# A change to a kernel

A Trainium2 kernel in raw Bass. Each change is traced through the code before it is run; then its result is given, and at the end why.

## The inputs

From the reference program:

~~~python
kernel_name = 'mk_xattn_seq_d1_seqx_r2_80a393'
~~~

The reference program's inputs, by name, type and shape:

~~~text
x: float32 [16, 512, 512]
ctx_1024: float32 [16, 512, 512]
L0_xattn_Wq: float32 [512, 512]
L0_xattn_bq: float32 [512]
L0_xattn_Wk: float32 [512, 512]
L0_xattn_bk: float32 [512]
L0_xattn_Wv: float32 [512, 512]
L0_xattn_bv: float32 [512]
L0_xattn_Wo: float32 [512, 512]
L0_xattn_bo: float32 [512]
L0_xattn_ln1_g: float32 [512]
L0_xattn_ln1_b: float32 [512]
L0_xattn_W1: float32 [512, 2048]
L0_xattn_b1: float32 [2048]
L0_xattn_W2: float32 [2048, 512]
L0_xattn_b2: float32 [512]
L0_xattn_ln2_g: float32 [512]
L0_xattn_ln2_b: float32 [512]
~~~

## The kernel

This version passes the check below. Parts that the changes do not touch are left out, as marked.

~~~python
import numpy as np
import concourse.bass as bass
from concourse import mybir
from contextlib import ExitStack
F32 = mybir.dt.float32
F32R = mybir.dt.float32r
BF16 = mybir.dt.bfloat16
U32 = mybir.dt.uint32
F16 = mybir.dt.float16
ALU = mybir.AluOpType
ACT = mybir.ActivationFunctionType
AX_X = mybir.AxisListType.X
P = 128
HEADS = 16
MASKED = -1e30
LN_EPS = 1e-5
PROB_BITS = 10
NORM_BOUND = 24.0
HALF_TOP = 16384.0
SUM_TOP = 8192.0
BACK = 2
class Item:
    def __init__(self, n):
        self.n, self.parity = n, n % 2
def due(window, slot, slots, items, first, span=1):
    for back in range(BACK + 1):
        k = slot + slots * back - first
        if 0 <= k < span and 0 <= window - back < items:
            yield Item(window - back), k
def after_first(steps):
    return [(item, k) for item, k in steps if item.n]
def wait_for(eng, sem, per, item, c):
    if per * item.n + c > 0:
        eng.wait_ge(sem, per * item.n + c)
def side_by_side(first, second, start, pace):
    at = 0
    for _ in first:
        at += 1
        if at > start and (at - start) % pace == 0:
            next(second)
    for _ in second:
        pass
class Bounds:
    def __init__(self, nc, stack, w1, w2, b1, g1, be1):
        def sb(name, shape, dt=F32):
            return stack.enter_context(nc.sbuf_tensor(name, shape, dt))
        def sem(name):
            return stack.enter_context(nc.semaphore(name))
        self.w1, self.w2 = (w.rearrange("r (c n) -> (r c) n", n=512) for w in (w1, w2))
        self.pairs = w2.shape[0] // (2 * P)
        self.mixed_w2 = nc.dram_tensor("mixed_w2", [P, self.pairs, 7, 256], F32, kind="Internal").ap()
        b1_cols, norm_cols = b1.shape[1], g1.shape[0] // P
        self.small_at = [(b1, slice(0, b1_cols))]
        for n, v in enumerate((g1, be1)):
            at = b1_cols + n * norm_cols
            self.small_at.append((v.rearrange("(p n) -> p n", p=P), slice(at, at + norm_cols)))
        self.b1_part, self.norm_part = slice(0, b1_cols), slice(b1_cols, b1_cols + 2 * norm_cols)
        self.small = sb("scan_small", [P, b1_cols + 2 * norm_cols])
        self.part = sb("scan_part", [P, 1])
        self.top = sb("scan_top", [P, 4])
        self.value = sb("scale_value", [P, 4])
        self.power = sb("scale_power", [P, 4])
        self.scale = sb("scale", [P, 4])
        self.evac = sb("scale_evac", [P, 4])
        self.less = sb("scale_less", [P, 1])
        self.rows = nc.dram_tensor("scan_rows", [P, 4], F32, kind="Internal").ap()
        self.cleared = sem("scan_cleared")
        self.small_loaded = sem("scan_small_loaded")
        self.seen = sem("scan_seen")
        self.mixed = sem("w2_mixed")
        self.mix_stored = sem("w2_mix_stored")
        self.kept = sem("scan_kept")
        self.spread = sem("scan_spread")
        self.gathered = sem("scan_gathered")
        self.step = sem("scale_step")
        self.ready = sem("scales_ready")
    def tiles(self, step):
        w, k = (self.w2, step) if step < self.pairs else (self.w1, step - self.pairs)
        return [w[(2 * k + n) * P:(2 * k + n + 1) * P, :] for n in (1, 0)]
    def column(self, step):
        return 1 if step < self.pairs else 0
def attention(nc, stack, xT, cT, weights, biases, ctx_rows, stored, load_first, load_vectors, bounds):
    B, D, S = xT.shape
    KT = D // P
    GROUPS = HEADS // 4
    HD = D // HEADS
    QT = S // P
    VW = 3 * HD + 2
    SLOTS = 12 * GROUPS
    SCALE = float(HD) ** -0.5
    PROB_BIAS = PROB_BITS * float(np.log(2.0))
    assert D == S == 512 and HD == 32 and B % 2 == 0 and B > BACK
    CTX_LOAD = 14
    CTX_SPLIT = 24
    X_LOAD = 28
    X_SPLIT = 37
    LIN = 32
    OUT = LIN + 4
    MAX_AT = LIN + 25
    ROW_AT = MAX_AT + 11
    ST_AT = ROW_AT + 6
    PV_AT = ST_AT + 3
    UNITS = [("v", 0), ("v", 1), ("k", 0), ("q", 0), ("v", 2), ("k", 1), ("q", 1), ("v", 3),
             ("k", 2), ("q", 2), ("k", 3), ("q", 3)]
    KQ_INDEX = {u: n for n, u in enumerate(u for u in UNITS if u[0] != "v")}
    GROUP_READY = {t: OUT + 4 * UNITS.index(("q", t)) + 1 for t in range(GROUPS)}
    FIRST_LOADS = LIN + 4 * UNITS.index(("v", QT - 1)) + 5 - SLOTS
    VECTOR_LOADS = GROUP_READY[GROUPS - 1] - SLOTS + 1
    SCAN_LOAD = 42
    SCAN_LOOK = SLOTS + 2
    MIX = SLOTS - 2
    MIX_STORE = SLOTS + 11
    SCANS = 2
    MAX_UNITS = [(0, (0, 1, 2, 3)), (1, (0, 1)), (1, (2, 3)), (2, (0,)), (2, (1,)), (2, (2,)), (2, (3,)),
                 (3, (0,)), (3, (1,)), (3, (2,)), (3, (3,))]
    NMAX = len(MAX_UNITS)
    ST_UNITS = [((0, 0),), ((1, 0), (3, 3 * P)), ((2, 0),)]
    ST_WIDTH = [4 * P, 4 * P, 2 * P]
    FIRST = ("v", "c", "k", "q")
    FIRST_SPLITS = {at: [(w, j) for j in range(KT)] for w, at in (("k", LIN + 1), ("q", LIN + 5))}
    FIRST_TURN = [("v", j // 2) if j % 2 == 0 else ("c", j // 2) for j in range(2 * KT)]
    SHARED_MOVES = 2
    NCHUNK = 2 * KT
    CONSTS = 5 + 3 + 3 + 2
    RAW = KT
    PROBS = 4
    def sem(name):
        return stack.enter_context(nc.semaphore(name))
    with ExitStack() as held:
        def sb(name, shape, dt):
            return held.enter_context(nc.sbuf_tensor(name, shape, dt))
        with ExitStack() as place:
            place.enter_context(nc.sbuf_tensor("first_at", [P, 4, KT, S], F32))
            first = place.enter_context(nc.sbuf_tensor("first", [P, len(FIRST), KT, S], F32))
        acts = {"c": sb("ctxT", [P, 2, KT, S], F32R), "x": sb("xT", [P, 2, KT, S], F32R)}
        stage = sb("stage", [P, 2, 2, 2, S], F32R)
        probs = sb("probs", [P, PROBS, S], F32)
        prob_hi = sb("prob_hi", [P, 4, S], F16)
        prob_lo = sb("prob_lo", [P, 4, S], F16)
        W = {w: sb(f"w{w}", [P, 2, KT, D], F32R) for w in "vkq"}
        raw = sb("raw", [P, RAW, D], F32)
        V = sb("V", [P, 2, QT, HEADS, VW], BF16)
        vf = sb("vf", [P, D], F32)
        heads = sb("heads", [P, GROUPS, 2, 4, S], F32R)
        maxima = sb("maxima", [P, 2, QT, 4], F32)
        negmax_parts = sb("negmax_parts", [P, 2, 4, QT], F32)
        rows = sb("rows", [P, 2, 32], F32)
        osum = sb("osum", [P, QT, HD], F32)
        onorm = sb("onorm", [P, 2, QT, 4, HD], F32)
        bias = {"k": sb("bk", [P, GROUPS], F32), "q": sb("bq", [P, GROUPS], F32)}
        identb = sb("identb", [P, P], BF16)
        mask_q = sb("mask_q", [P, S], BF16)
        mask_q0 = sb("mask_q0", [P, P], BF16)
        mask_k = sb("mask_k", [P, 2, P], BF16)
        mask_k0 = sb("mask_k0", [P, 1, P], BF16)
        lin_ps = held.enter_context(nc.psum_tensor("lin_ps", [P, 2, 512], F32))
        max_ps = held.enter_context(nc.psum_tensor("max_ps", [P, 2, 512], F32))
        st_ps = held.enter_context(nc.psum_tensor("st_ps", [P, 2, 512], F32))
        o_ps = held.enter_context(nc.psum_tensor("o_ps", [P, 2, 512], F32))
    consts = sem("consts")
    const_loaded = sem("const_loaded")
    first_rows = sem("first_rows")
    first_loaded = [sem(f"first_loaded{i}") for i in range(KT * len(FIRST))]
    raw_loaded = [sem(f"raw_loaded{i}") for i in range(RAW)]
    hi_done = sem("hi_done")
    lo_done = sem("lo_done")
    lin_step = sem("lin_step")
    kq_hi = sem("kq_hi")
    lin_out = sem("lin_out")
    v_hi = sem("v_hi")
    v_mid = sem("v_mid")
    v_lo = sem("v_lo")
    heads_loaded = [sem(f"heads_loaded{t}") for t in range(GROUPS)]
    max_done = sem("max_done")
    max_passed = sem("max_passed")
    max_read = sem("max_read")
    neg_step = sem("neg_step")
    rows_ready = sem("rows_ready")
    rows_loaded = [sem(f"rows_loaded{i}") for i in range(2)]
    st_done = sem("st_done")
    exp_done = sem("exp_done")
    pl_done = sem("pl_done")
    pv_done = sem("pv_done")
    o_step = sem("o_step")
    o_out = sem("o_out")
    def chunk_of(kind, j):
        return {"c": 3 * KT, "x": 4 * KT}[kind] + j
    firsts = {"v": W["v"], "c": acts["c"], "k": W["k"], "q": W["q"]}
    def first_tile(kind):
        return FIRST.index(kind)
    def first_split(chunks, split_chunk):
        for kind, j in chunks:
            g = first_tile(kind)
            n = FIRST_TURN.index((kind, j)) if kind in "vc" else g * KT + j
            split_chunk(n, first_loaded[g * KT + j], first[:, g, j, :], firsts[kind][:, :, j, :])
    def heads_moves(t):
        for part in range(3):
            for i in range(4):
                four = stage[32 * i:32 * i + 32, t % 2, :, :, :].rearrange("p a b n -> p (a b) n")
                pick = (four[:, 0:3:2, :], four[:, 1:3, :], four[:, 0:4:3, :])[part]
                yield heads[32 * part:32 * part + 32, t, :, i, :].bitcast(F32), pick.bitcast(F32)
    def sync(sp):
        sources = {"v": weights["v"], "c": cT[0], "k": weights["k"], "q": weights["q"]}
        for kind, j in FIRST_TURN + [(k, j) for k in "kq" for j in range(KT)]:
            g = first_tile(kind)
            sp.dma_start(first[:, g, j, :], sources[kind][j * P:(j + 1) * P, :]
                         ).then_inc(first_loaded[g * KT + j], 16)
            if (kind, j) == ("k", KT - 1):
                for w in "kq":
                    sp.dma_start(bias[w][:, :], biases[w]).then_inc(const_loaded, 16)
        for j in range(KT):
            sp.dma_start(raw[:, j, :], xT[0, j * P:(j + 1) * P, :]).then_inc(raw_loaded[j], 16)
        sp.wait_ge(consts, 1)
        sp.dma_start(ctx_rows.rearrange("(b s) d -> b s d", s=S)[:, 0, :],
                     onorm[0:B, 0, :, :, :].rearrange("p q h d -> p (q h d)")).then_inc(first_rows, 16)
        for src, at in bounds.small_at:
            sp.dma_start(bounds.small[:, at], src).then_inc(bounds.small_loaded, 16)
        def source(a, item, j):
            return a[item.n, j * P:(j + 1) * P, :]
        for window in range(B + BACK):
            for s in range(SLOTS):
                for item, _ in due(window, s, SLOTS, B, SCAN_LOAD):
                    for n, src in enumerate(bounds.tiles(item.n)):
                        wait_for(sp, lo_done, NCHUNK, item, chunk_of("x", n) + 1)
                        sp.dma_start(raw[:, n, :], src).then_inc(raw_loaded[n], 16)
                for item, _ in due(window, s, SLOTS, B, MIX_STORE):
                    if item.n < bounds.pairs:
                        blocks = raw[:, :, :].rearrange("p i (h n) -> p (i h) n", n=256)
                        wait_for(sp, bounds.mixed, 5, item, 5)
                        for at, src in ((slice(0, 2), blocks[:, 0:4:3, :]), (slice(2, 4), blocks[:, 1:3, :]),
                                        (slice(4, 7), blocks[:, 4:7, :])):
                            sp.dma_start(bounds.mixed_w2[:, item.n, at, :], src).then_inc(bounds.mix_stored, 16)
                if (window, s) == (B, SCAN_LOOK - SLOTS + 2):
                    sp.wait_ge(bounds.kept, B)
                    sp.dma_start(bounds.rows, bounds.top[:, :]).then_inc(bounds.spread, 16)
                    sp.wait_ge(bounds.spread, 16)
                    sp.dma_start(raw[:, 0, :], bounds.rows.rearrange("p c -> (p c)").rearrange("(a n) -> a n", a=1)
                                 .to_broadcast([P, 4 * P])).then_inc(bounds.gathered, 16)
                for t in range(GROUPS):
                    for item, _ in due(window, s, SLOTS, B, GROUP_READY[t]):
                        wait_for(sp, lin_out, len(UNITS), item, UNITS.index(("q", t)) + 1)
                        wait_for(sp, st_done, SLOTS, item, 12 * t + 12 - SLOTS)
                        for n, (dst, src) in enumerate(heads_moves(t)):
                            if item.n == 0 and t < SHARED_MOVES and n % 2:
                                continue
                            sp.dma_start(dst, src).then_inc(heads_loaded[t], 16)
                if (window, s) == (B, FIRST_LOADS):
                    sp.wait_ge(lin_step, SLOTS * (B - 1) + 4 * UNITS.index(("v", QT - 1)) + 4)
                    for i in range(2):
                        sp.wait_ge(stored[i], 32 * GROUPS // 2)
                    load_first(sp)
                if (window, s) == (B, VECTOR_LOADS):
                    sp.wait_ge(lin_step, SLOTS * B)
                    load_vectors(sp)
                for j in range(KT):
                    for item, _ in after_first(due(window, s, SLOTS, B, CTX_LOAD + j)):
                        src = source(cT, item, j)
                        wait_for(sp, lo_done, NCHUNK, item, chunk_of("x", j) + 1 - NCHUNK)
                        if j < SCANS:
                            wait_for(sp, bounds.seen, SCANS, item, 2)
                        if item.n <= bounds.pairs:
                            wait_for(sp, bounds.mix_stored, 48, item, 0)
                        sp.dma_start(raw[:, j, :], src).then_inc(raw_loaded[j], 16)
                    for item, _ in after_first(due(window, s, SLOTS, B, X_LOAD + 2 * j)):
                        src = source(xT, item, j)
                        wait_for(sp, lo_done, NCHUNK, item, chunk_of("c", j) + 1)
# ... lines 267 to 300 left out
                           base=0, pattern=[[-1, P]], channel_multiplier=1).then_inc(consts, 1)
        for tile, n in ((mask_k, 2), (mask_k0, 1)):
            for i in range(n):
                pool.affine_select(out=tile[:, i, :], in_=zeros, compare_op=ALU.is_gt, fill=MASKED,
                                   base=0, pattern=[[1, P]], channel_multiplier=-1).then_inc(consts, 1)
        pool.wait_ge(consts, CONSTS - 2)
        pool.memset(mask_q0[0:1, 0:1], 0.0).then_inc(consts, 1)
        pool.memset(mask_k0[0:1, :, 0:1], 0.0).then_inc(consts, 1)
        for window in range(B + BACK):
            for s in range(SLOTS):
                for item, k in due(window, s, SLOTS, B, ST_AT, SLOTS):
                    w = ST_WIDTH[k % 3]
                    wait_for(pool, exp_done, SLOTS, item, k + 1)
                    wait_for(pool, pv_done, SLOTS, item, k + 1 - 4)
                    pool.tensor_tensor(prob_lo[:, k % 4, 0:w], probs[:, k % PROBS, 0:w],
                                       prob_hi[:, k % 4, 0:w], ALU.subtract).then_inc(pl_done, 1)
                for n, (out, in0, op, in1) in enumerate(((4, 0, ALU.add, 1), (5, 2, ALU.add, 3), (6, 1, ALU.add, 2),
                                                         (0, 0, ALU.subtract, 2), (3, 3, ALU.subtract, 1))):
                    for item, _ in due(window, s, SLOTS, B, MIX + 3 * n):
                        if item.n >= bounds.pairs:
                            continue
                        block = raw[:, :, :].rearrange("p i (h n) -> p (i h) n", n=256)
                        if n == 0:
                            for i in range(SCANS):
                                wait_for(pool, raw_loaded[i], 48, item, 32)
                            wait_for(pool, lo_done, NCHUNK, item, chunk_of("x", KT - 1) + 1)
                        if n == 3:
                            wait_for(pool, bounds.seen, SCANS, item, SCANS + 2)
                        if n >= 3:
                            wait_for(pool, bounds.mixed, 5, item, 3)
                        pool.tensor_tensor(block[:, out, :], block[:, in0, :], block[:, in1, :], op
                                           ).then_inc(bounds.mixed, 1)
                yield
    def scalar(act):
        def split(item, kind, j):
            wait_for(act, raw_loaded[j], 48 if j < SCANS else 32, item, 16 if kind == "x" else 0)
            act.activation(acts[kind][:, 0, j, :], raw[:, j, :], ACT.Copy).then_inc(hi_done, 1)
        def split_first(n, loaded, src, parts):
            act.wait_ge(loaded, 16)
            act.activation(parts[:, 0, :], src, ACT.Copy).then_inc(hi_done, 1)
        first_split(FIRST_TURN, split_first)
        for window in range(B + BACK):
            for s in range(SLOTS):
                if window == 0:
                    first_split(FIRST_SPLITS.get(s, []), split_first)
                for n, (kind, t) in enumerate(UNITS):
                    if kind == "v":
                        for item, _ in due(window, s, SLOTS, B, OUT + 4 * n):
                            wait_for(act, lin_step, SLOTS, item, 4 * n + 4)
                            wait_for(act, pv_done, SLOTS, item, 1 - SLOTS)
                            act.activation(V[:, item.parity, t, :, HD:2 * HD],
                                           lin_ps[:, n % 2, :].rearrange("p (h d) -> p h d", d=HD), ACT.Copy
                                           ).then_inc(v_hi, 1)
                        for item, _ in due(window, s, SLOTS, B, OUT + 4 * n + 1):
                            wait_for(act, lin_out, len(UNITS), item, n + 1)
                            act.activation(V[:, item.parity, t, :, 2 * HD:3 * HD],
                                           vf[:, :].rearrange("p (h d) -> p h d", d=HD), ACT.Copy
                                           ).then_inc(v_mid, 1)
                    else:
                        for item, _ in due(window, s, SLOTS, B, OUT + 4 * n):
                            wait_for(act, lin_step, SLOTS, item, 4 * n + 4)
                            wait_for(act, heads_loaded[(t - 2) % GROUPS], 192, item, 192 if t > 1 else 0)
                            if item.n == 0 and (kind, t) == ("k", 0):
                                act.wait_ge(const_loaded, 32)
                            act.activation(stage[:, t % 2, "qk".index(kind), 0, :], lin_ps[:, n % 2, :],
                                           ACT.Identity, bias=bias[kind][:, t:t + 1]).then_inc(kq_hi, 1)
                for t in range(SHARED_MOVES):
                    if s + SLOTS * window == GROUP_READY[t]:
                        act.wait_ge(lin_out, UNITS.index(("q", t)) + 1)
                        for n, (dst, src) in enumerate(heads_moves(t)):
                            if n % 2:
                                act.dma_start(dst, src).then_inc(heads_loaded[t], 16)
                for j in range(KT):
                    for item, _ in after_first(due(window, s, SLOTS, B, CTX_SPLIT + 2 * j)):
                        wait_for(act, lin_step, SLOTS, item, 4 * UNITS.index(("k", 3)) + j + 1 - SLOTS)
                        split(item, "c", j)
                    for item, _ in due(window, s, SLOTS, B, X_SPLIT + 2 * j):
                        wait_for(act, lin_step, SLOTS, item, 4 * UNITS.index(("q", 3)) + j + 1 - SLOTS)
                        split(item, "x", j)
                for item, k in due(window, s, SLOTS, B, ST_AT, SLOTS):
                    w = ST_WIDTH[k % 3]
                    wait_for(act, st_done, SLOTS, item, k + 1)
                    wait_for(act, pl_done, SLOTS, item, k + 1 - PROBS)
                    wait_for(act, pv_done, SLOTS, item, k + 1 - 4)
                    act.activation(probs[:, k % PROBS, 0:w], st_ps[:, k % 2, 0:w], ACT.Exp, bias=PROB_BIAS,
                                   scale=SCALE)
                    act.activation(prob_hi[:, k % 4, 0:w], st_ps[:, k % 2, 0:w], ACT.Exp, bias=PROB_BIAS,
                                   scale=SCALE
                                   ).then_inc(exp_done, 1)
                yield
    def vector(dve):
        def split(item, kind, j):
            wait_for(dve, hi_done, NCHUNK, item, chunk_of(kind, j) + 1)
            dve.tensor_tensor(acts[kind][:, 1, j, :], raw[:, j, :], acts[kind][:, 0, j, :], ALU.subtract
                              ).then_inc(lo_done, 1)
        def split_first(n, loaded, src, parts):
            dve.wait_ge(hi_done, n + 1)
            dve.tensor_tensor(parts[:, 1, :], src, parts[:, 0, :], ALU.subtract).then_inc(lo_done, 1)
        first_split(FIRST_TURN, split_first)
        dve.memset(bounds.top[:, 0:SCANS], 0.0).then_inc(bounds.cleared, 1)
        def scales(dve):
            w1, w2, b1, norm = (bounds.top[:, n:n + 1] for n in range(4))
            value, power, scale, evac = bounds.value, bounds.power, bounds.scale, bounds.evac
            dve.wait_ge(bounds.kept, B + 1)
            dve.tensor_scalar(value[:, 0:2], bounds.top[:, 0:2], 1e-12, None, ALU.max).then_inc(bounds.step, 1)
            dve.tensor_scalar(value[:, 2:3], norm, NORM_BOUND, 1e-12, ALU.mult, ALU.max).then_inc(bounds.step, 1)
            dve.tensor_scalar(evac[:, 0:1], norm, 2.0 * D, None, ALU.mult).then_inc(bounds.step, 1)
            dve.wait_ge(bounds.step, 3)
            dve.scalar_tensor_tensor(out=value[:, 3:4], in0=w1, scalar=evac[:, 0:1], in1=b1,
                                     op0=ALU.mult, op1=ALU.add).then_inc(bounds.step, 1)
            dve.wait_ge(bounds.step, 4)
            dve.tensor_scalar(value[:, 3:4], value[:, 3:4], 1e-12, None, ALU.max).then_inc(bounds.step, 1)
            dve.wait_ge(bounds.step, 5)
            dve.tensor_scalar(power[:, :].bitcast(U32), value[:, :].bitcast(U32), 0x7F800000, None, ALU.bitwise_and
                              ).then_inc(bounds.step, 1)
            dve.wait_ge(bounds.step, 6)
            dve.reciprocal(scale[:, :], power[:, :]).then_inc(bounds.step, 1)
            dve.wait_ge(bounds.step, 7)
            dve.tensor_scalar(scale[:, 0:4:2], scale[:, 0:4:2], HALF_TOP, None, ALU.mult).then_inc(bounds.step, 1)
            dve.tensor_scalar(scale[:, 1:4:2], scale[:, 1:4:2], SUM_TOP, None, ALU.mult).then_inc(bounds.step, 1)
            dve.wait_ge(bounds.step, 9)
            dve.tensor_tensor(evac[:, 0:1], scale[:, 0:1], scale[:, 2:3], ALU.mult).then_inc(bounds.step, 1)
            dve.tensor_tensor(evac[:, 1:2], scale[:, 1:2], scale[:, 3:4], ALU.mult).then_inc(bounds.step, 1)
            dve.wait_ge(bounds.step, 11)
            dve.reciprocal(evac[:, 2:4], evac[:, 0:2]).then_inc(bounds.step, 1)
            dve.wait_ge(bounds.step, 12)
            dve.tensor_tensor(evac[:, 0:1], evac[:, 2:3], scale[:, 3:4], ALU.mult).then_inc(bounds.ready, 1)
            dve.tensor_scalar(bounds.less[:, :], evac[:, 3:4], -1.0, None, ALU.mult).then_inc(bounds.ready, 1)
        for window in range(B + BACK):
            for s in range(SLOTS):
                if window == 0:
                    first_split(FIRST_SPLITS.get(s, []), split_first)
                if (window, s) == (0, SLOTS - 1):
                    dve.wait_ge(bounds.small_loaded, 16 * len(bounds.small_at))
                    for column, at in ((2, bounds.b1_part), (3, bounds.norm_part)):
                        dve.tensor_reduce(bounds.top[:, column:column + 1], bounds.small[:, at], AX_X, ALU.max,
                                          apply_absolute_value=True).then_inc(bounds.seen, 1)
                for item, _ in due(window, s, SLOTS, B, SCAN_LOOK):
                    for n in range(SCANS):
                        wait_for(dve, raw_loaded[n], 48, item, 32)
                    wait_for(dve, bounds.kept, 1, item, 0)
                    dve.tensor_reduce(bounds.part[:, :], raw[:, 0:SCANS, :].rearrange("p i n -> p (i n)"), AX_X, ALU.max,
                                      apply_absolute_value=True).then_inc(bounds.seen, SCANS)
                    wait_for(dve, bounds.seen, SCANS, item, SCANS + 2)
                    if item.n == 0:
                        dve.wait_ge(bounds.cleared, 1)
                    top = bounds.top[:, bounds.column(item.n):bounds.column(item.n) + 1]
                    dve.tensor_tensor(top, top, bounds.part[:, :], ALU.max).then_inc(bounds.kept, 1)
                if (window, s) == (B, SCAN_LOOK - SLOTS + 10):
                    dve.wait_ge(bounds.gathered, 16)
                    dve.tensor_reduce(bounds.top[:, :], raw[:, 0, :].rearrange("p (r c) -> p c r", c=4), AX_X, ALU.max
                                      ).then_inc(bounds.kept, 1)
                    scales(dve)
                for h in range(HEADS):
                    t, i = h // 4, h % 4
                    o = o_ps[:, h % 2, 0:QT * VW].rearrange("p (q w) -> p q w", w=VW)
                    for item, _ in due(window, s, SLOTS, B, PV_AT + 3 * h + 3):
                        wait_for(dve, pv_done, SLOTS, item, 3 * h + 3)
                        wait_for(dve, o_out, HEADS, item, h)
                        dve.tensor_reduce(osum[:, :, :],
                                          o[:, :, 0:3 * HD].rearrange("p q (c d) -> p q d c", c=3),
                                          AX_X, ALU.add).then_inc(o_step, 1)
                        dve.reciprocal(o[:, :, 3 * HD], o[:, :, 3 * HD]).then_inc(o_step, 1)
                    for item, _ in due(window, s, SLOTS, B, PV_AT + 3 * h + 4):
                        wait_for(dve, o_step, 2 * HEADS, item, 2 * h + 2)
                        if i == 0:
                            wait_for(dve, stored[t % 2], 64, item, 32 * (t // 2))
                            if t == 0 and item.n == 0:
                                dve.wait_ge(first_rows, 16)
                        dve.tensor_tensor(onorm[:, t % 2, :, i, :], osum[:, :, :],
                                          o[:, :, 3 * HD].unsqueeze(2).to_broadcast([P, QT, HD]), ALU.mult
                                          ).then_inc(o_out, 1)
                for t in range(GROUPS):
                    for item, _ in due(window, s, SLOTS, B, ROW_AT + 12 * t):
                        wait_for(dve, max_read, NMAX * GROUPS, item, NMAX * (t + 1))
                        wait_for(dve, rows_ready, GROUPS, item, t)
                        by_head = maxima[:, t % 2, :, :].rearrange("p q h -> p h q")
                        hi, lo = negmax_parts[:, 0, :, :], negmax_parts[:, 1, :, :]
                        dve.tensor_scalar(hi.bitcast(F32R), by_head, -1.0, None, ALU.mult).then_inc(neg_step, 1)
                        wait_for(dve, neg_step, 2 * GROUPS, item, 2 * t + 1)
                        dve.scalar_tensor_tensor(out=lo.bitcast(F32R), in0=by_head, scalar=-1.0, in1=hi,
                                                 op0=ALU.mult, op1=ALU.subtract).then_inc(neg_step, 1)
                        wait_for(dve, neg_step, 2 * GROUPS, item, 2 * t + 2)
                        wait_for(dve, rows_loaded[t % 2], 128, item, 64 * (t // 2))
                        dve.transpose(rows[:, t % 2, :].bitcast(U32),
                                      negmax_parts[:, :, :, :].rearrange("p c h q -> p (c h q)").bitcast(U32)
                                      ).then_inc(rows_ready, 1)
                for j in range(KT):
                    for item, _ in after_first(due(window, s, SLOTS, B, CTX_SPLIT + 2 * j + 2)):
                        split(item, "c", j)
                    for item, _ in due(window, s, SLOTS, B, X_SPLIT + 2 * j + 2):
                        split(item, "x", j)
                for n, (kind, t) in enumerate(UNITS):
                    if kind == "v":
                        vr = vf[:, :].rearrange("p (h d) -> p h d", d=HD)
                        for item, _ in due(window, s, SLOTS, B, OUT + 4 * n):
                            wait_for(dve, v_hi, QT, item, t + 1)
                            wait_for(dve, v_lo, QT, item, t)
                            dve.tensor_tensor(vr, lin_ps[:, n % 2, :].rearrange("p (h d) -> p h d", d=HD),
                                              V[:, item.parity, t, :, HD:2 * HD], ALU.subtract
                                              ).then_inc(lin_out, 1)
                        for item, _ in due(window, s, SLOTS, B, OUT + 4 * n + 2):
                            wait_for(dve, v_mid, QT, item, t + 1)
                            dve.tensor_tensor(V[:, item.parity, t, :, 0:HD], vr,
                                              V[:, item.parity, t, :, 2 * HD:3 * HD], ALU.subtract
                                              ).then_inc(v_lo, 1)
                    else:
                        qk = "qk".index(kind)
                        for item, _ in due(window, s, SLOTS, B, OUT + 4 * n):
                            wait_for(dve, kq_hi, len(KQ_INDEX), item, KQ_INDEX[kind, t] + 1)
                            if item.n == 0 and (kind, t) == ("k", 0):
                                dve.wait_ge(const_loaded, 32)
                            dve.scalar_tensor_tensor(out=stage[:, t % 2, qk, 1, :], in0=lin_ps[:, n % 2, :],
                                                     scalar=bias[kind][:, t:t + 1], in1=stage[:, t % 2, qk, 0, :],
                                                     op0=ALU.add, op1=ALU.subtract).then_inc(lin_out, 1)
                for t in range(GROUPS):
                    for item, k in due(window, s, SLOTS, B, MAX_AT + 12 * t, 12):
                        if k < NMAX:
                            q, hs = MAX_UNITS[k]
                            n = NMAX * t + k
                            if k == 0:
                                wait_for(dve, rows_ready, GROUPS, item, t - 1)
                            wait_for(dve, max_done, NMAX * GROUPS, item, n + 1)
                            w = P * (q + 1)
                            scores = max_ps[:, (MAX_AT + 12 * t + k) % 2, 0:len(hs) * w]
                            scores = scores.rearrange("p (h n) -> p h n", n=w)
                            mask = mask_q[:, S - w:S] if q else mask_q0[:, :]
                            dve.sem_inc(max_passed, 1)
                            for a, h in enumerate(hs):
                                last = dve.tensor_tensor_reduce(
                                    out=scores[:, a, :], in0=scores[:, a, :], in1=mask, scale=1.0,
                                    scalar=MASKED, op0=ALU.add, op1=ALU.max, accum_out=maxima[:, t % 2, q, h:h + 1])
                            last.then_inc(max_read, 1)
                yield
    def tensor(pe):
        def scores_for_max(item, t, k):
            q, hs = MAX_UNITS[k]
            bank = (MAX_AT + 12 * t + k) % 2
            n = NMAX * t + k
            if item.n == 0 and (t, k) == (0, 0):
                pe.wait_ge(consts, CONSTS)
            if k == 0:
                wait_for(pe, heads_loaded[t], 192, item, 192)
            wait_for(pe, max_read, NMAX * GROUPS, item, (n, n - 2)[k] if k < 2 else n - 1)
            w = P * (q + 1)
            for a, i in enumerate(hs):
                last = pe.matmul(max_ps[:, bank, a * w:(a + 1) * w], heads[0:96, t, 0, i, q * P:(q + 1) * P],
                                 heads[0:96, t, 1, i, 0:w], start=(a == 0), stop=(a == len(hs) - 1),
                                 skip_group_check=True)
            last.then_inc(max_done, 1)
        def linear(window, s):
            for n, (kind, t) in enumerate(UNITS):
                a = acts["x" if kind == "q" else "c"]
                for item, j in due(window, s, SLOTS, B, LIN + 4 * n, 4):
                    first = item.n == 0
                    if n == 0 and first:
                        pe.wait_ge(lo_done, FIRST_TURN.index(("c", j)) + 1)
                    elif n in (0, UNITS.index(("q", 0))):
                        wait_for(pe, lo_done, NCHUNK, item, chunk_of("cx"[n > 0], j) + 1)
                    elif first and (kind, t) == ("k", 0) and j == 0:
                        pe.wait_ge(lo_done, 3 * KT)
                    if j == 0:
                        wait_for(pe, lin_out, len(UNITS), item, n - 1)
                    for m, (aw, aa) in enumerate(((0, 0), (0, 1), (1, 0))):
                        if kind == "v":
                            last = pe.matmul(lin_ps[:, n % 2, :], a[:, aw, j, t * P:(t + 1) * P],
                                             W[kind][:, aa, j, :], start=(j == 0 and m == 0),
# ... lines 568 to 573 left out
        def maximum_scores(window, s):
            for t in range(GROUPS):
                for item, k in due(window, s, SLOTS, B, MAX_AT + 12 * t, 12):
                    if k < NMAX:
                        scores_for_max(item, t, k)
# ... lines 579 to 611 left out
        def masks(window, s, opens):
            for item, k in due(window, s, SLOTS, B, ST_AT, SLOTS):
                unit = ST_UNITS[k % 3]
                tiles = st_ps[:, k % 2, :].rearrange("p (c n) -> p c n", n=P)[:, 0:KT:unit[-1][1] // P or KT, :]
                if opens:
                    wait_for(pe, exp_done, SLOTS, item, k + 1 - 2)
                last = pe.matmul(tiles, identb[:, :], mask_k[:, 0:len(unit), :] if k % 3 else mask_k0[:, :, :],
                                 start=opens, stop=not opens, skip_group_check=True)
                if not opens:
                    last.then_inc(st_done, 1)
        for window in range(B + BACK):
# ... lines 623 to 647 left out
    programs.o_read = (o_out, HEADS * B)
    return programs
class Programs:
    def __init__(self, sync, gpsimd, scalar, vector, tensor):
        self.sync, self.gpsimd, self.scalar, self.vector, self.tensor = sync, gpsimd, scalar, vector, tensor
FRONT_VECTORS = ("bo", "g1", "be1")
BACK_VECTORS = ("b2", "g2", "be2")
class Early:
    def __init__(self, nc, stack, d):
        self.FIRST, self.RAW, self.U = 4, 6, 2
        with ExitStack() as place:
            def sb(name, shape, dt=F32):
                return place.enter_context(nc.sbuf_tensor(name, shape, dt))
# ... lines 661 to 666 left out
        self.stored = [stack.enter_context(nc.semaphore(f"stored{i}")) for i in range(2)]
        self.raw_loaded = [stack.enter_context(nc.semaphore(f"w_loaded{i}")) for i in range(self.RAW)]
        self.o_loaded = [stack.enter_context(nc.semaphore(f"o_loaded{u}")) for u in range(self.U)]
        self.x_loaded = stack.enter_context(nc.semaphore("x_loaded"))
        self.columns_loaded = stack.enter_context(nc.semaphore("columns_loaded"))
        self.front_loaded = stack.enter_context(nc.semaphore("front_loaded"))
        self.back_loaded = stack.enter_context(nc.semaphore("back_loaded"))
    def load_blocks(self, sp, u, rows, loaded):
        for b in range(P // 32):
            src = rows.rearrange("(a t) (j b f) -> b t j a f", t=32, f=32, b=P // 32)[b]
            dst = self.o_in[32 * b:32 * b + 32, u, :].rearrange("t (j a f) -> t j a f", f=32, a=P // 32)
            sp.dma_start(dst, src).then_inc(loaded[u], 16)
    def load_tokens(self, sp, ctx_rows, x):
        for u in range(self.U):
            self.load_blocks(sp, u, ctx_rows[u * P:(u + 1) * P, :], self.o_loaded)
        sp.dma_start(self.x_in[:, :, :], x.rearrange("(u p) n -> p u n", p=P)).then_inc(self.x_loaded, 16)
    def load_first(self, sp, ctx_rows, x, wo, columns):
        T = self.U * P
        for n in range(self.FIRST):
            sp.dma_start(self.raw[:, n, :], wo[n * P:(n + 1) * P, :]).then_inc(self.raw_loaded[n], 16)
        self.load_tokens(sp, ctx_rows[0:T, :], x[0:T, :])
        for tile, src in columns:
            sp.dma_start(tile[:, :], src).then_inc(self.columns_loaded, 16)
    def load_vectors(self, sp, vectors):
        for names, loaded in ((FRONT_VECTORS, self.front_loaded), (BACK_VECTORS, self.back_loaded)):
            for v in names:
                src = vectors[v].rearrange("(a n) -> a n", a=1)
                sp.dma_start(self.vec[v][:, :], src.to_broadcast([P, src.shape[1]])).then_inc(loaded, 16)
def feed(nc, stack, ctx_rows, x, wo, w1, w2, b1c, bvc, early, out, bounds, before):
    N, D = x.shape
    FF = w1.shape[1]
    KT, FT = D // P, FF // P
    U = early.U
    T = U * P
    CHUNKS = N // T
    SLOTS = FT
    assert early.FIRST == KT
    assert D == 512 and FT == 16 and N % T == 0 and CHUNKS % 2 == 0 and CHUNKS > BACK
    LOAD = 0
    ADD_BO = 2
    OTR = 2
    PROJ = 5
    RES = 6
# ... lines 710 to 716 left out
    STORE = RES2 + 9
    W1Q = FF // 512
    RAW = early.RAW
    PAIRS = FT // 2
    PRODUCTS = 7
    HALVES = ((0, 1, 2, 3), (4, 5, 6))
    HS = 4
    HF = 3
    def sem(name):
        return stack.enter_context(nc.semaphore(name))
# ... lines 727 to 729 left out
    x1_rows = nc.dram_tensor("x1_rows", [T, D], F32, kind="Internal").ap()
    with ExitStack() as held:
        def sb(name, shape, dt=F32):
            return held.enter_context(nc.sbuf_tensor(name, shape, dt))
        def skip(name, nbytes):
            sb(name, [P, nbytes], mybir.dt.uint8)
# ... lines 736 to 759 left out
        front = held.enter_context(nc.psum_tensor("front", [P, 2, 512], F32))
        h_ps = held.enter_context(nc.psum_tensor("h_ps", [P, 2, 512], F32))
        acc = held.enter_context(nc.psum_tensor("acc", [P, 4, 512], F32))
# ... lines 763 to 807 left out
    def w1_chunks(f):
        return KT + order.index(("w1", 4 * (f // (FT // W1Q)) + KT - 1)) + 1
    def w2_chunks(p):
        return KT + order.index(("w2", (PRODUCTS * (p + 1) - 1) // 2)) + 1
    def heads_group(n):
        last = 2 * n + 1
        end = 13824 + 7168 * (last // PRODUCTS) + 512 * (PRODUCTS + last % PRODUCTS + 1)
        return min((end - 1) // 16384, 4)
    def split_slot(n):
        return n if n < KT else PROJ + (n - KT) * 2 // 3
    def raw_slot(n):
        k = n % RAW
        return raw[:, k, :] if k < early.FIRST else more_raw[:, k - early.FIRST, :]
    def part_of(n, part):
        if n >= KT and order[n - KT][0] == "w2":
            return chunks[n][1][part]
        return chunks[n][1][:, part, :]
    def raw_of(n):
        if n >= KT and order[n - KT][0] == "w2":
            return raw_slot(n).rearrange("p (h n) -> p h n", h=2)
        return raw_slot(n)
    def weights_due(window, slot, behind=0):
        if window <= BACK:
            return [n for n in range(len(chunks)) if split_slot(n) + behind == slot + SLOTS * window]
        return []
    LNS = 2 * U + 4
    scale_w1, scale_w2, scale_x1, scale_h = (bounds.scale[:, n:n + 1] for n in range(4))
# ... lines 835 to 837 left out
    BV_AT = PROJ - 1
    bv_parts = turned[:, 1, :, :, 0:P]
    def sync(sp):
        def token_rows(a, item):
            return a[item.n * T:(item.n + 1) * T, :]
        for window in range(CHUNKS + BACK):
            for s in range(SLOTS):
                for item, _ in after_first(due(window, s, SLOTS, CHUNKS, LOAD)):
                    src_o, src_x = token_rows(ctx_rows, item), token_rows(x, item)
                    wait_for(sp, x1_turned, U, item, 0)
# ... lines 848 to 875 left out
    def gpsimd(pool):
        for window in range(CHUNKS + BACK):
            for s in range(SLOTS):
                for u in range(U):
                    if (window, s) == (0, BV_AT + 2 + u):
                        pool.wait_ge(x_loaded, 16)
                        pool.wait_ge(bo_step, 3)
                        pool.tensor_tensor(x_in[:, u, :], x_in[:, u, :], (vec["bo"] if u else bo_row0)[:, :], ALU.add
                                           ).then_inc(bo_added, 1)
                    for item, _ in after_first(due(window, s, SLOTS, CHUNKS, ADD_BO + u)):
                        wait_for(pool, x_loaded, 16, item, 16)
                        added = vec["bo"] if u or item.parity else bo_row0
# ... lines 888 to 906 left out
        def root(norm, item):
            wait_for(act, ln_var[norm], 1, item, 1)
            act.activation(sd[:, norm, :], ve[:, norm, :], ACT.Sqrt).then_inc(ln_sd[norm], 1)
        for window in range(CHUNKS + BACK):
# ... lines 911 to 974 left out
        def statistics(norm, item, u, tile):
            dve.bn_stats(stats[:, norm, u, :], tile).then_inc(ln_step[norm], 1)
        def variance(norm, item, tiles):
            wait_for(dve, ln_step[norm], LNS, item, U)
            dve.tensor_copy(gate[:, norm, :], stats[:, norm, 0, 0:1]).then_inc(ln_step[norm], 1)
            for u in range(U):
                dve.bn_aggr(mv[:, norm, u, :], stats[:, norm, u, :]).then_inc(ln_step[norm], 1)
            wait_for(dve, ln_step[norm], LNS, item, 2 * U + 1)
            dve.tensor_scalar(ve[:, norm, :], mv[:, norm, :, 1], LN_EPS, None, ALU.add).then_inc(ln_var[norm], 1)
            for u, tile in enumerate(tiles):
                dve.scalar_tensor_tensor(out=tile, in0=tile, scalar=mv[:, norm, u, 0:1],
                                         in1=vec[f"g{norm + 1}"][:, :], op0=ALU.subtract, op1=ALU.mult
                                         ).then_inc(ln_scaled[norm], 1)
# ... lines 988 to 1005 left out
        for window in range(CHUNKS + BACK):
# ... lines 1007 to 1108 left out
    def tensor(pe):
        for window in range(CHUNKS + BACK):
            for s in range(SLOTS):
# ... lines 1112 to 1164 left out
                yield
    return Programs(sync, gpsimd, scalar, vector, tensor)
INPUTS = ["xT", "cT", "x", "Wq", "Wk", "Wv", "Wo", "W1", "W2", "bq", "bk", "bv", "b1",
          "bo", "g1", "be1", "b2", "g2", "be2"]
FEED_AFTER = 38
FEED_PACE = 2
def build(nc, a, out):
    tokens, d = a["x"].shape
    ctx_rows = nc.dram_tensor("ctx_rows", [tokens, d], F32, kind="Internal").ap()
    vectors = {v: a[v] for v in FRONT_VECTORS + BACK_VECTORS}
    with ExitStack() as stack:
        bounds = Bounds(nc, stack, a["W1"], a["W2"], a["b1"], a["g1"], a["be1"])
        b1c = stack.enter_context(nc.sbuf_tensor("b1c", list(a["b1"].shape), F32))
        bvc = stack.enter_context(nc.sbuf_tensor("bvc", list(a["bv"].shape), F32))
# ... lines 1179 to 1186 left out
        def _(sp):
            side_by_side(one.sync(sp), two.sync(sp), one.full_slots + FEED_AFTER, FEED_PACE)
        @block.gpsimd
        def _(pool):
            side_by_side(one.gpsimd(pool), two.gpsimd(pool), one.full_slots + FEED_AFTER, FEED_PACE)
        @block.scalar
        def _(act):
            side_by_side(one.scalar(act), two.scalar(act), one.full_slots + FEED_AFTER, FEED_PACE)
        @block.vector
        def _(dve):
            side_by_side(one.vector(dve), two.vector(dve), one.full_slots + FEED_AFTER, FEED_PACE)
        @block.tensor
        def _(pe):
            side_by_side(one.tensor(pe), two.tensor(pe), one.full_slots + FEED_AFTER, FEED_PACE)
def kernel(**inputs):
    import concourse.bacc as bacc
    from concourse.bass_utils import run_bass_kernel_spmd
    def given(name):
        return np.asarray(inputs[name])
    def columns(v):
        return v.reshape(-1, P).T
    x, ctx = given("x"), given("ctx_1024")
    b, s, d = x.shape
# ... lines 1210 to 1217 left out
    for name in INPUTS:
        arrays["in_" + name] = np.ascontiguousarray(layout[name])
        args[name] = nc.dram_tensor("in_" + name, arrays["in_" + name].shape, F32, kind="ExternalInput").ap()
    out = nc.dram_tensor("out", [b * s, d], F32, kind="ExternalOutput").ap()
    build(nc, args, out)
    result = run_bass_kernel_spmd(nc, [arrays], core_ids=[0])
    return result.results[0]["out"].reshape(b, s, d)
~~~

## The check

Each version is built for the chip and then run in the instruction-level simulator with its race detector on. The run must end, and the outputs must be finite and agree with the reference within bounds. A version can fail by a data race, a semaphore race, a deadlock, NaN or inf, wrong values, a read of memory that it has not written, or a refusal by the build. The simulator fills memory that was never written with NaN and refuses most reads of bytes that still belong to an earlier tile.

## Change 1, to the kernel above

~~~diff
--- before.py
+++ after.py
@@ -93,7 +93,7 @@
     CTX_LOAD = 14
     CTX_SPLIT = 24
     X_LOAD = 28
-    X_SPLIT = 37
+    X_SPLIT = 33
     LIN = 32
     OUT = LIN + 4
     MAX_AT = LIN + 25
~~~

### Trace

1. The diff has one hunk: `X_SPLIT = 37` becomes `X_SPLIT = 33`. It moves the x splits: on scalar to slots `X_SPLIT + 2 * j` = 33, 35, 37, 39 (formerly 37 to 43), on vector to `X_SPLIT + 2 * j + 2` = 35, 37, 39, 41 (formerly 39 to 45). Touched: `raw`, `acts["x"]`, semaphores `hi_done`, `lo_done`, `raw_loaded`, and a wait on `lin_step`. No shape or allocation changes.

2. Steady state, item n ≥ 1. Scalar waits `lin_step` for 48n + 44 + j + 1 − 48, the previous item's q3 product j. PE issues that at LIN + 44 + j = 76 + j, which is window n slot 28 + j, before slot 33 + 2j. Does `raw` hold x in time? Sync issues x loads at 28, 30, 32, 34, and `split` waits `raw_loaded[j]`. The c lo splits end on vector at slot 32, before x lo at 35, so c chunks still precede x chunks. Per item `hi_done` counts c0..c3 then x0..x3, as `chunk_of` assumes. This closes for n ≥ 1.

3. Window 0 also holds `FIRST_SPLITS`, with k at LIN + 1 = 33 and q at LIN + 5 = 37. The numbering assumed by the waits is v/c 0..7, k 8..11, q 12..15, x 16..19. Do the moved x splits still come after q? On scalar, `first_split(FIRST_SPLITS.get(s, []), split_first)` runs at the top of each slot. The new order of `hi_done` increments is: v/c 1..8; slot 33 k 9..12, then x0 13; slot 35 x1 14; slot 37 q0..q3 15..18, then x2 19; slot 39 x3 20. Previously slot 37 issued q as 13..16 and then x0 as 17. The counts no longer match their chunks.

4. Is there a deadlock? Vector at slot 35 reaches `split(item, "x", 0)`, which waits `hi_done` ≥ 16 + 0 + 1 = 17. That now needs scalar's q2 in slot 37. Before that, scalar passes slot 36: `lin_step` ≥ 4 needs PE's unit v0, which waits only for `lo_done` up to `FIRST_TURN.index(("c", j)) + 1` ≤ 8. In slot 37, q splits wait only for `first_loaded`, and precede the v_mid wait on `lin_out`. So 17 is reached and vector continues. No cycle.

5. Is vector's q split still ordered after scalar's q write? At slot 37 vector runs `dve.wait_ge(hi_done, n + 1)` with n = 12..15, so it waits 13, 14, 15, 16. It then reads `parts[:, 0, :]`, which is `W["q"][:, 0, j, :]`. Having passed 17 in slot 35, vector knows q0 (15), q1 (16) and q2 (17) have completed. For q3 the wait of 16 is already met, but q3's own increment is the 18th.

6. Does another wait between cover q3? Vector slot 36 has `wait_for(dve, v_hi, QT, item, t + 1)`, value 1, posted by scalar in slot 36 before q. Its `v_lo` wait is zero. The vector q splits come at the top of slot 37, before that slot's x1 wait of 18, which comes after the read. Both scalar and vector are separate engines; the Trainium skill's architecture page says engines run in parallel and synchronize only through semaphores. So scalar's write of `W["q"][:, 0, 3, :]` and vector's read of it for `parts[:, 1, :]` are unordered.

7. Remaining consumers. `lo_done` order on vector: v/c 8, k 12, x0 13, q 14..17, x1 18, x2 19, x3 20. PE's (k, 0) waits 12 and is covered. PE's q unit waits 17 + j: 17 covers x0 and all of q, 18 x1, 19 x2, 20 x3. That closes. Vector's x1, x2, x3 wait for 18, 19, 20 on `hi_done`, and their own increments are 14, 19, 20, which are covered. `SCAN_LOAD` at 42 waits for `lo_done` 17 and 18 for raw 0 and 1; x0 is 13 and x1 is 18, so it is covered too.

8. Weighing: the semaphore is incremented by scalar alone, so it is a miscounted order rather than competing incrementers. Timing may let q3 finish before vector gets there (vector has several operations between), so values may well come out right, but no semaphore orders that pair on any schedule. The race detector should report the write by scalar and read by vector of the high part of Wq chunk 3. Forecast: a data race.

Verdict before the run: it fails with a data race (chance of passing: 4 in 100).

### Result

The version failed with a data race.

~~~text
RaceCondition: Single-core race (core 0)
READ(wq) without proper synchronization with prior op WRITE(wq) which is Activation instruction #19, but this READ is only synchronized with Activation instructions through #18.
Prior Instruction I-6707 : ACT Activation wait:S[first_loaded15]>=16 out=[dt.float32r@wq_set+1536:[[4096, 128], [1, 512]]] in=[dt.float32@first_set+7680:[[8192, 128], [1, 512]], 0, 1, 0] func=ActivationFunctionType.Copy  update:S[hi_done]++1
Current Instruction I-14583 : DVE TensorTensor wait:S[hi_done]>=16 out=[dt.float32r@wq_set+3584:[[4096, 128], [1, 512]]] in=[dt.float32@first_set+7680:[[8192, 128], [1, 512]], dt.float32r@wq_set+1536:[[4096, 128], [1, 512]]] op=AluOpType.subtract  update:S[lo_done]++1
~~~

## Trying a fix

Steps 3, 5 and 6 found this: the vector wait `S[hi_done]>=16` admits the read of `wq` chunk 3, which needs increment 18, Activation instruction #19. The repair must restore q as 13 to 16 ahead of x0, so `FIRST_SPLITS` moves and `X_SPLIT = 33` stays.

~~~diff
--- before.py
+++ after.py
@@ -118,5 +118,5 @@
     ST_WIDTH = [4 * P, 4 * P, 2 * P]
     FIRST = ("v", "c", "k", "q")
-    FIRST_SPLITS = {at: [(w, j) for j in range(KT)] for w, at in (("k", LIN + 1), ("q", LIN + 5))}
+    FIRST_SPLITS = {at: [(w, j) for j in range(KT)] for w, at in (("k", LIN), ("q", LIN + 1))}
     FIRST_TURN = [("v", j // 2) if j % 2 == 0 else ("c", j // 2) for j in range(2 * KT)]
     SHARED_MOVES = 2
~~~

With k at slot 32 and q at the top of slot 33, both engines issue k, q, then x0, so `hi_done` and `lo_done` again match 9 to 12, 13 to 16 and 17 to 20. The earlier splits wait only for startup loads and earlier splits, so no cycle forms. The two slots keep distinct dictionary keys, and no tile moves. What remains is a hazard of the earlier x splits in the left-out lines, which looks unlikely. Chance of passing: 92 in 100.

The patched version passed the check.

The run confirms that the patched version is free of the reported race and of deadlock in the simulator; it was not run on a chip. The patch cures the fault and keeps every x split at its new slot. It gives up q splits that followed the v0 copies in slot 36 and, in window 0, x0 and x1 splits ahead of q on scalar (x0 alone on vector). "must restore" is too strong: wait counts renumbered to the new order would also do.

## Why change 1 failed

The rule comes from the code: `dve.wait_ge(hi_done, n + 1)` covers chunk n by itself only if that chunk's increment is among scalar's first n + 1; otherwise another wait must cover it. For q3, n is 15 and the increment became the 18th, while the largest count vector had waited for was 17. Before the change, slot 37 ran `first_split` ahead of that slot's x0 split, which kept the order. On a chip the results can be wrong: a stale read would corrupt the low part of Wq chunk 3; whether timing hides it was not run.

The trace in hindsight. Steps 3, 5 and 6 decided it and hold: the renumbered counts, the wait that falls short for q3, and no intervening wait.

Step 4's freedom from deadlock rested partly on PE lines left out; the failing run stopped at the race, so it does not settle that for the failing version. Step 2's claim that 33 suits n ≥ 1 fits the patched version, which keeps 33 for every item and passed.

To carry over. When an instruction that increments a counted semaphore moves past others that increment it, list the producer's increments in issue order, the first window included. Compare each with the largest count its consumer has waited for before the use, and look for another wait that orders the pair where that count falls short.
